# Transformer layer with rotary causal attention and top-2 mixture of experts

A Trainium2 kernel in raw Bass, and a series of changes to it. Each change is traced through the code, then its result is given.

A first block normalises eight batches of 1024 tokens, stores the rows and their transposes to scratch, and ranks the tokens for 16 experts. The second block walks 32 units, one per batch and group of four heads; each unit runs twelve steps of scores, exponentials and value products while the operands of the next unit are prepared. Batches 0 and 1 also scatter token lists, batches 2 to 4 run the expert tiles, and batches 5 to 7 combine expert rows with the attention result. All five engines follow their own unrolled or looped streams, and counting semaphores order every shared buffer, with values computed from batch, unit, step or tile numbers. PSUM banks such as m0 and m1 are reused several times per unit, ordered by pairs of full and used counts.

## The inputs

The reference program's inputs, by name, type and shape:

~~~text
L0_attn_x: float32 [8, 1024, 256]
L0_attn_Wq: float32 [256, 256]
L0_attn_Wk: float32 [256, 256]
L0_attn_Wv: float32 [256, 256]
L0_attn_Wo: float32 [256, 256]
L0_ffn_gate_w: float32 [16, 256]
L0_ffn_expert_w: float32 [16, 256, 256]
L0_ffn_expert_b: float32 [16, 256]
~~~

## The kernel

This version passes the check below. Parts that the changes do not touch are left out, as marked.

~~~python
from contextlib import ExitStack
import numpy as np
import concourse.bass as bass
from concourse import mybir
F32 = mybir.dt.float32
BF16 = mybir.dt.bfloat16
I32 = mybir.dt.int32
ALU = mybir.AluOpType
ACT = mybir.ActivationFunctionType
X = mybir.AxisListType.X
ds = bass.ds
P = 128
B, S, D = 8, 1024, 256
H, DK = 16, 16
G = 4
HG = H // G
GD = HG * DK
C = D // P
TB = S // P
T = B * TB
N = B * S
E = 16
MT = 2 * N // P + E
PAIRS = MT // 2
PU = 6
B_MOE, B_COMB = 2, 5
B_LAST = B - 1
CU = 4
assert (B_COMB - B_MOE) * G * PU == PAIRS
HALF = S // 2
SCALE = DK ** -0.5
SAFE = 60.0
NORM2 = SAFE / SCALE
BIG = -3.0e38
EPS = 1e-5
STEPS = [(1, j) for j in range(8)] + [(0, j) for j in range(4)]
NS = len(STEPS)
EX = 2 * NS
MK = NS - 4
SLOTS_Q = [0, 0, 0, 1, 1, 2]
SLOTS_K = [0, 1, 2, 0, 1, 0]
CREDIT = 2
NLOAD = 7
def first_q(k):
    hf, j = STEPS[k]
    return max(HALF * hf, P * j)
def width(k):
    return HALF * (STEPS[k][0] + 1) - first_q(k)
def is_diag(k):
    hf, j = STEPS[k]
    return j * P >= HALF * hf
def wait(eng, sem, value):
    if isinstance(value, int) and value <= 0:
        return
    eng.wait_ge(sem, value)
def wait_apart(eng, sem, value, tick):
    eng.wait_ge(sem, value)
    eng.sem_inc(tick, 1)
def build(nc, a):
    xnt_d = nc.dram_tensor("xnt_scratch", [B, P, C, S], F32, kind="Internal").ap()
    xn_d = nc.dram_tensor("xn_scratch", [N, D], F32, kind="Internal").ap()
    h_d = nc.dram_tensor("h_scratch", [N, D], F32, kind="Internal").ap()
    y_d = nc.dram_tensor("y_scratch", [MT * P, D], F32, kind="Internal").ap()
    list_d = nc.dram_tensor("list_scratch", [P * MT, 1], I32, kind="Internal").ap()
    part_d = [nc.dram_tensor(f"part_scratch{i}", [3, 2, DK, HG * S], BF16, kind="Internal").ap() for i in range(2)]
    max_d = [nc.dram_tensor(f"max_scratch{i}", [3, HG, TB, P], BF16, kind="Internal").ap() for i in range(2)]
    x_rows = a["x"].rearrange("b s d -> (b s) d")
    out_rows = a["out"].rearrange("b s d -> (b s) d")
    with ExitStack() as ctx:
        def sb(name, shape, dt=F32, to=ctx):
            return to.enter_context(nc.sbuf_tensor(name, shape, dt))
        def sem(name):
            return ctx.enter_context(nc.semaphore(name))
# ... lines 74 to 81 left out
        w_top = sb("w_top", [P, 2, T])
        y_row = sb("y_row", [P, 2, T], I32)
        list_at = sb("list_at", [P, 2, T], I32)
        token = sb("token", [P, T], I32)
        tile_expert = sb("tile_expert", [1, MT], I32)
        zero_i = sb("zero_i", [P, MT], I32)
        s_const = sem("s_const")
        s_made = sem("s_made")
        s_tick = sem("s_tick")
        with ExitStack() as p1:
            def sb1(name, shape, dt=F32):
                return sb(name, shape, dt, p1)
            def ps1(name, shape, dt=F32):
                return p1.enter_context(nc.psum_tensor(name, shape, dt))
# ... lines 96 to 140 left out
            s_xn_st = [sem(f"s_xn_st{i}") for i in range(2)]
            s_xt_st = [sem(f"s_xt_st{i}") for i in range(2)]
            s_r = sem("s_r")
            s_ract = sem("s_ract")
            s_rpe = sem("s_rpe")
            s_zero = sem("s_zero")
            s_list0 = sem("s_list0")
            with nc.Block() as block:
                @block.sync
                def _(sp):
                    sp.dma_start(xin[0][:], a["x"][0].rearrange("(t p) d -> p t d", p=P)).then_inc(s_x[0], 16)
                    sp.dma_start(xin[1][:], a["x"][1].rearrange("(t p) d -> p t d", p=P)).then_inc(s_x[1], 16)
                    sp.dma_start(ident[:], a["ident"]).then_inc(s_const, 16)
                    sp.dma_start(constf[:], a["upper"]).then_inc(s_const, 16)
                    sp.dma_start(gate[:], a["gate_wT"].rearrange("(c p) e -> p c e", p=P)).then_inc(s_const, 16)
                    sp.dma_start(iota_e[:], a["iota_e"]).then_inc(s_const, 16)
                    sp.dma_start(iota_m[:], a["iota_m"]).then_inc(s_const, 16)
                    sp.dma_start(work[0][:, 0, 0:2 * HG], a["headsum"]).then_inc(s_const, 16)
                    sp.dma_start(wv[:], a["Wv"].rearrange("(c p) n -> p c n", p=P)).then_inc(s_const, 16)
                    sp.dma_start(wo[:], a["Wo"].rearrange("(c p) n -> p c n", p=P)).then_inc(s_const, 16)
                    sp.dma_start(wqk[:], a["Wqk"]).then_inc(s_const, 16)
                    sp.dma_start(cosT[:], a["cosT"]).then_inc(s_const, 16)
                    sp.dma_start(sinT[:], a["sinT"]).then_inc(s_const, 16)
                    sp.wait_ge(s_zero, 1)
                    sp.dma_start(list_d.rearrange("(p m) o -> p (m o)", p=P), zero_i[:]).then_inc(s_list0, 16)
                    def turn_over(i, more):
                        for par in range(2):
                            n = 2 * i + par
                            wait_apart(sp, s_ln, n + 1, s_tick)
                            sp.dma_start(xn_d[ds(n * S, S)].rearrange("(t p) d -> p t d", p=P), xin[par][:]).then_inc(s_xn_st[par], 16)
                            wait_apart(sp, s_xt, n * 4 + 4, s_tick)
                            sp.dma_start(xnt_d[ds(n, 1)].rearrange("o p c s -> p (o c) s"), xt[par][:]).then_inc(s_xt_st[par], 16)
                            if more:
                                wait_apart(sp, s_xn_st[par], 16 * (i + 1), s_tick)
                                sp.dma_start(xin[par][:], a["x"][ds(n + 2, 1)].rearrange("o (t p) d -> p (o t) d", p=P)).then_inc(s_x[par], 16)
                    with sp.Fori(0, B // 2 - 1) as i:
                        turn_over(i, True)
                    turn_over(B // 2 - 1, False)
                    for par in range(2):
                        sp.wait_ge(s_xn_st[par], 16 * (B // 2))
                        sp.wait_ge(s_xt_st[par], 16 * (B // 2))
                    sp.wait_ge(s_const, 16 * 11)
                    sp.wait_ge(s_list0, 16)
                @block.gpsimd
                def _(pool):
                    pool.memset(zero_i[:], 0).then_inc(s_zero, 1)
                    pool.iota(token[:], pattern=[[P, T]], base=0, channel_multiplier=1)
                    pool.memset(ones_b[:], 1.0)
                    pool.memset(onesT[:], 1.0)
                    pool.memset(ones_e[:], 1.0).then_inc(s_made, 1)
                @block.vector
                def _(dve):
                    dve.wait_ge(s_const, 16 * 11)
                    dve.wait_ge(s_made, 1)
                    dve.tensor_copy(identb[:], ident[:])
                    dve.tensor_copy(upper_b[:], constf[:])
                    dve.tensor_copy(headsum[:], work[0][:, 0, 0:2 * HG]).then_inc(s_made, 1)
                    with dve.Fori(0, B // 2) as i:
                        for par in range(2):
                            n = 2 * i + par
                            dve.wait_ge(s_x[par], 16 * (i + 1))
                            for t in range(TB):
                                last = dve.bn_stats(stat[:, t, :], xin[par][:, t, :])
                            last.then_inc(s_var, 1)
                            wait_apart(dve, s_var, 3 * n + 1, s_tick)
                            for t in range(TB):
                                last = dve.bn_aggr(mv[:, t, :], stat[:, t, :])
                            last.then_inc(s_var, 1)
                            dve.wait_ge(s_var, 3 * n + 2)
                            dve.tensor_scalar(vareps[:], mv[:, :, 1], EPS, None, ALU.add).then_inc(s_var, 1)
                            dve.wait_ge(s_std, n + 1)
                            dve.reciprocal(rstd[:], std[:]).then_inc(s_lgc, 1)
# ... lines 213 to 217 left out
                            dve.wait_ge(s_lg, n + 1)
                            dve.tensor_copy(logit[:, ds(n * TB, TB), :], lg[:]).then_inc(s_lgc, 1)
                    step = [0]
                    def then(ins):
                        step[0] += 1
                        ins.then_inc(s_r, 1)
                        dve.wait_ge(s_r, step[0])
                    def over_e(v):
                        return v.unsqueeze(2).broadcast_to([P, T, E])
# ... lines 227 to 275 left out
                                           inc[0:1, :].unsqueeze(1).broadcast_to([1, MT, E]), ALU.is_ge))
                    then(dve.tensor_reduce(te_f[:], ge[:, :, 0:E - 1], X, ALU.add))
                    then(dve.tensor_copy(tile_expert[:], te_f[:]))
                N_HOT, N_SUB = 12, 14
                @block.tensor
                def _(pe):
                    pe.wait_ge(s_const, 16 * 11)
                    with pe.Fori(0, B // 2) as i:
                        for par in range(2):
                            n = 2 * i + par
                            pe.wait_ge(s_ln, n + 1)
                            for q in range(4):
                                pe.wait_ge(s_xt, 4 * n)
                                for t in range(2):
                                    for c in range(C):
                                        last = pe.transpose(turn[q][:, 2 * t + c, :], xin[par][:, 2 * q + t, c * P:(c + 1) * P], ident[:])
                                last.then_inc(s_turn, 1)
                            pe.wait_ge(s_xt, 4 * n + 4)
                            pe.wait_ge(s_lgc, 2 * n)
                            for t in range(TB):
                                for c in range(C):
                                    last = pe.matmul(lg[:, t, :], xt[par][:, c, t * P:(t + 1) * P], gate[:, c, :], start=(c == 0), stop=(c == C - 1))
                            last.then_inc(s_lg, 1)
                    pe.wait_ge(s_r, N_HOT)
                    for hh in range(2):
                        rhs = hotb[:, hh * T // 2:(hh + 1) * T // 2, :]
                        pe.matmul(rank[:, hh], upper_b[:], rhs, start=True, stop=True)
                        last = pe.matmul(turn[2 + hh][:].rearrange("p a b -> p (a b)"), ones_b[:], rhs, start=True, stop=True)
                    last.then_inc(s_rpe, 1)
                @block.scalar
                def _(act):
                    def copy_out(i, first):
                        for par in range(2):
                            n = 2 * i + par
                            act.wait_ge(s_var, 3 * n + 3)
                            act.activation(std[:], vareps[:], ACT.Sqrt).then_inc(s_std, 1)
                            if not first:
                                act.wait_ge(s_xt_st[par], 16 * i)
                                act.wait_ge(s_lg, n - 1)
                            for q in range(4):
                                act.wait_ge(s_turn, 4 * n + q + 1)
                                act.activation(xt[par][:].rearrange("p c (t s) -> p t c s", s=P)[:, 2 * q:2 * q + 2],
                                               turn[q][:].rearrange("p (t c) s -> p t c s", c=C), ACT.Copy).then_inc(s_xt, 1)
                    copy_out(0, True)
                    with act.Fori(1, B // 2) as i:
                        copy_out(i, False)
                    act.wait_ge(s_r, N_SUB)
                    act.activation(work[2][:], work[2][:], ACT.Exp).then_inc(s_ract, 1)
                    act.activation(pick[:], pick[:], ACT.Exp).then_inc(s_ract, 1)
        xT = sb("xT", [P, C, S])
        rot_a = sb("rot_a", [P, S])
        rot_b = sb("rot_b", [P, S])
        qk = sb("qk", [P, S])
# ... lines 329 to 356 left out
        def ps(name, shape, dt=F32):
            return ctx.enter_context(nc.psum_tensor(name, shape, dt))
# ... lines 359 to 376 left out
        def kind(b):
            return "plain" if b < B_MOE else "moe" if b < B_COMB else "comb"
        def walk(eng, unit):
            for b in range(B_MOE):
                for g in range(G):
                    unit(b, g, "plain")
            with eng.Fori(B_MOE, B_COMB) as b:
                for g in range(G):
                    unit(b, g, "moe")
            with eng.Fori(B_COMB, B_LAST) as b:
                for g in range(G):
                    unit(b, g, "comb")
            for g in range(G):
                unit(B_LAST, g, "comb")
        def has_prev(b, g):
            return not (isinstance(b, int) and b == 0 and g == 0)
        def has_prev_batch(b):
            return not (isinstance(b, int) and b == 0)
# ... lines 395 to 400 left out
        def tile_c0(b, g):
            return G * CU * (b - B_COMB) + CU * g
        def crounds(b, g):
            return G * CU // 2 * (b - B_COMB) + CU // 2 * g
        with nc.Block() as block:
            @block.tensor
            def _(pe):
# ... lines 408 to 410 left out
                def project_qk(n, gn, hf, bn):
                    if gn == 0 and hf == 0:
                        wait(pe, s_["xT_in"], 16 * (bn + 1))
                    bank = (m0, m1)[hf]
                    for c in range(C):
                        last = pe.matmul(bank[:], wqk[:, gn, c, :], xT[:, c, hf * HALF:(hf + 1) * HALF], start=(c == 0), stop=(c == C - 1))
                    last.then_inc(s_["qk_full"], 1)
# ... lines 418 to 423 left out
                def norms(n):
                    wait(pe, s_["sq"], n + 1)
                    for t in range(TB):
                        last = pe.matmul(m2[:, t * 2 * HG:(t + 1) * 2 * HG], squares[:, t * P:(t + 1) * P], headsum[:], start=True, stop=True)
                    last.then_inc(s_["n_full"], 1)
                def norm_turn(n):
                    wait(pe, s_["n_used"], n + 1)
                    pe.transpose(m0[0:1, 0:P], nmax[:], ident[:]).then_inc(s_["nt_full"], 1)
                def scores(u, g, k, pr):
                    hf, j = STEPS[k]
                    sl = g % 2
                    wait(pe, s_["exp"], EX * u + 2 * k + pr - 1)
                    for hh in range(2):
                        h = 2 * pr + hh
                        last = pe.matmul(st_ps[pr][:, hh, 0:width(k)], k_op[sl][0:99, h, j * P:(j + 1) * P],
                                         q_op[sl][0:99, h, first_q(k):first_q(k) + width(k)], start=True, stop=True)
                    last.then_inc(s_["st"], 1)
                def values(u, g, k):
                    hf, j = STEPS[k]
                    sl = g % 2
                    first, final = j == 0, k in (7, 11)
                    if first:
                        wait(pe, s_["o_copied"], 2 * u + (1 - hf))
                        if k == 0:
                            wait(pe, s_["v_used"], u + 1)
                    if is_diag(k):
                        wait(pe, s_["pmask"], MK * u + k - 3)
                    else:
                        wait(pe, s_["exp"], EX * u + 2 * k + 2)
                    at = first_q(k) - HALF * hf
                    for h in range(HG):
                        last = pe.matmul(acc[32 * h:32 * h + 32, at:at + width(k)], v_op[sl][:, j, h, :], prob[k % 3][:, h, 0:width(k)],
                                         start=first, stop=final, tile_position=(0, 32 * h))
                    last.then_inc(s_["pv"], 1)
                def out_turn(u, half):
                    bank = m1 if half == 0 else m0
                    wait(pe, s_["o_copied"], 2 * u + half + 1)
                    for t in range(4):
                        last = pe.transpose(bank[:, t * P:(t + 1) * P], o_t[half][:, t * P:(t + 1) * P], ident[:])
                    last.then_inc(s_["o_full"], 1)
                def attn_turn(bp, i, bank):
                    t0 = (4, 6, 0, 2)[i]
                    for t in range(2):
                        for c in range(C):
                            last = pe.transpose(bank[:, (2 * t + c) * P:(2 * t + c + 1) * P], attn[:, t0 + t, c * P:(c + 1) * P], ident[:])
                    last.then_inc(s_["e_full"], 1)
                def out_project(bp, i, bank):
                    t0 = (4, 6, 0, 2)[i]
                    for t in range(2):
                        for c in range(C):
                            last = pe.matmul(bank[:, t * D:(t + 1) * D], attn_t[:, c, (t0 + t) * P:(t0 + t + 1) * P], wo[:, c, :],
                                             start=(c == 0), stop=(c == C - 1))
                    last.then_inc(s_["w_full"], 1)
                def expert_turn(b, g, p):
                    wait(pe, s_xm[p % 3], 32 * (round0(b, g, 3) + p // 3 + 1))
# ... lines 479 to 490 left out
                def unit(b, g, kd):
# ... lines 492 to 503 left out
                    def free(*kinds):
                        take([(kk + "_used", done[kk]) for kk in kinds if not (isinstance(done[kk], int) and done[kk] <= 0)])
                    if moe and g == 0:
                        wait(pe, s_["ew_in"], 32)
                    for k in range(NS):
                        if k == 0:
                            wait(pe, s_load[g % 2], 16 * NLOAD * ((u // 2 + 1) if isinstance(u, int) else (2 * b + g // 2 + 1)))
                        scores(u, g, k, 0)
                        scores(u, g, k, 1)
                        if k == 0 and nxt:
                            free("nt", "o", "w")
                            project_qk(n, gn, 0, bn)
                            done["qk"] += 1
                        if moe and k % 2 == 0:
                            free("mt", "qk", "o", "e", "w")
                            expert_turn(b, g, k // 2)
# ... lines 520 to 544 left out
                        if k == 6 and nxt:
                            free("v", "mm", "e")
                            norms(n)
                            done["n"] += 1
                        if tail and k in (7, 9):
                            free("qk", "o", "nt", "w")
                            wait(pe, s_["e_used"], 4 * (b - 1) + k - 6)
                            out_project(b - 1, k - 7, m0)
                            done["w"] += 1
                            free("mt", "e", "w")
                            out_project(b - 1, k - 6, m1)
                            done["w"] += 1
                        if k == 8 and nxt:
# ... lines 558 to 570 left out
                project_qk(0, 0, 1, 0)
                project_v(0, 0)
                wait(pe, s_["v_used"], 1)
                norms(0)
                wait(pe, s_["qk_used"], 2)
                norm_turn(0)
                walk(pe, unit)
                U = G * B
                values(U - 1, G - 1, NS - 2)
                values(U - 1, G - 1, NS - 1)
                out_turn(U - 1, 1)
                wait(pe, s_["o_used"], 2 * U)
                for i in range(4):
                    wait(pe, s_["e_used"], 4 * (B - 1) + i - 1)
                    attn_turn(B - 1, i, (m1, m2)[i % 2])
                for i in range(4):
                    wait(pe, s_["w_used"], 4 * (B - 1) + i - 1)
                    wait(pe, s_["e_used"], 4 * (B - 1) + i + 1)
                    out_project(B - 1, i, (m0, acc)[i % 2])
            @block.scalar
            def _(act):
                def exps(u, k, pr):
                    wait(act, s_["pv"], NS * u + k - 2)
                    wait(act, s_["st"], EX * u + 2 * k + pr + 1)
                    act.activation(prob[k % 3][:, 2 * pr:2 * pr + 2, 0:width(k)], st_ps[pr][:, :, 0:width(k)], ACT.Exp,
                                   scale=SCALE).then_inc(s_["exp"], 1)
                def copy_v(n, sl):
                    wait(act, s_["v_full"], n + 1)
                    wait(act, s_["pv"], NS * (n - 1))
                    act.activation(v_op[sl][:, :, :, 0:DK], m2[:].rearrange("p (t h d) -> p t h d", t=TB, h=HG), ACT.Copy).then_inc(s_["v_used"], 1)
                def square(n):
                    wait(act, s_["rot"], 2 * n + 2)
                    wait(act, s_["n_full"], n)
                    act.activation(squares[:], qk[:], ACT.Square).then_inc(s_["sq"], 1)
                def copy_o(u, half):
                    wait(act, s_["pv"], NS * u + (8, 12)[half])
                    wait(act, s_["o_used"], 2 * (u - 1) + half + 1)
                    act.activation(o_t[half][:], acc[:], ACT.Copy).then_inc(s_["o_copied"], 1)
                def copy_attn(bp, i, bank):
                    t0 = (4, 6, 0, 2)[i]
                    wait(act, s_["e_full"], 4 * bp + i + 1)
                    wait(act, s_["w_full"], 4 * bp)
                    act.activation(attn_t[:].rearrange("p c (t s) -> p t c s", s=P)[:, t0:t0 + 2],
                                   bank[:].rearrange("p (t c s) -> p t c s", t=2, c=C), ACT.Copy).then_inc(s_["e_used"], 1)
                def copy_tokens(m, p):
                    wait(act, s_["mt_full"], m + 1)
                    wait(act, s_["mm_full"], CREDIT + m - 1)
                    act.activation(xt_m[p % 2][:].rearrange("p t c s -> p (t c s)"), m1[:], ACT.Copy).then_inc(s_["mt_used"], 1)
                def relu(m, p):
                    wait(act, s_["mm_used"], m + 1)
                    act.activation(y_m[p % 2][:], y_m[p % 2][:], ACT.Relu).then_inc(s_["y_relu"], 1)
                def unit(b, g, kd):
                    u = G * b + g
                    n = u + 1
                    prev, nxt = has_prev(b, g), has_next(b, g)
                    tail = g == 0 and has_prev_batch(b)
                    moe = kd == "moe"
                    m = pair0(b, g) if moe else None
                    for k in range(NS):
                        exps(u, k, 0)
                        exps(u, k, 1)
                        if moe and k % 2 == 0:
                            copy_tokens(m + k // 2, k // 2)
                        if k == 2 and nxt:
                            copy_v(n, (g + 1) % 2)
                        if k == 2 and prev:
                            copy_o(u - 1, 1)
                        if tail and k in (4, 5):
                            copy_attn(b - 1, 2 * (k - 4), m1)
                            copy_attn(b - 1, 2 * (k - 4) + 1, m2)
                        if k == 5 and nxt:
                            square(n)
                        if moe and k % 2 == 1:
                            relu(m + k // 2, k // 2)
                        if k == 9:
                            copy_o(u, 0)
# ... lines 647 to 650 left out
                U = G * B
# ... lines 652 to 655 left out
            def _(dve):
                def rotate(n, hf):
# ... lines 658 to 661 left out
                    dve.tensor_tensor(rot_a[:, cols], bank[:], cosT[:, cols], ALU.mult)
                    dve.stream_shuffle(rot_b[:, cols], bank[:], [i ^ HG for i in range(32)]).then_inc(s_["qk_used"], 1)
                def split(n):
                    wait(dve, s_["rot"], 2 * n + 2)
                    wait(dve, s_["part_out"], 16 * n)
                    dve.tensor_copy(parts[:, 0, :], qk[:]).then_inc(s_["split"], 1)
                    wait(dve, s_["split"], 4 * n + 1)
                    dve.tensor_tensor(rot_a[:], qk[:], parts[:, 0, :], ALU.subtract).then_inc(s_["split"], 1)
                    wait(dve, s_["split"], 4 * n + 2)
                    dve.tensor_copy(parts[:, 1, :], rot_a[:]).then_inc(s_["split"], 1)
                    wait(dve, s_["split"], 4 * n + 3)
                    dve.tensor_tensor(parts[:, 2, :], rot_a[:], parts[:, 1, :], ALU.subtract).then_inc(s_["split"], 1)
                def norm_max(n):
                    wait(dve, s_["n_full"], n + 1)
                    dve.tensor_reduce(nmax[:], m2[:, 0:TB * 2 * HG], X, ALU.max).then_inc(s_["n_used"], 1)
                def bound(n, sl):
                    wait(dve, s_["nt_full"], n + 1)
                    dve.tensor_reduce(nbound[:], m0[0:1, 0:P], X, ALU.max).then_inc(s_["nt_used"], 1)
                    wait(dve, s_["nt_used"], n + 1)
                    wait(dve, s_["max_out"], 16 * n)
                    dve.tensor_scalar(flag[:], nbound[:], NORM2, None, ALU.is_gt)
                    dve.memset(maxrow[:], 0.0).then_inc(s_["maxready"], 1)
                def normalise(u, g, half):
                    bank = (m1 if half == 0 else m0)[:].rearrange("p (t h d) -> p t h d", t=4, h=HG)
                    t0 = 4 * (1 - half)
                    wait(dve, s_["o_full"], 2 * u + half + 1)
                    dve.reciprocal(inv[:], bank[:, :, :, DK]).then_inc(s_["o_inv"], 1)
                    wait(dve, s_["o_inv"], 2 * u + half + 1)
                    dve.tensor_tensor(attn[:, t0:t0 + 4, g * GD:(g + 1) * GD].rearrange("p t (h d) -> p t h d", h=HG),
                                      bank[:, :, :, 0:DK], inv[:].unsqueeze(3).broadcast_to([P, 4, HG, DK]), ALU.mult).then_inc(s_["o_used"], 1)
                def add_resid(bp, i, bank):
                    wait(dve, s_["w_full"], 4 * bp + i + 1)
                    wait(dve, s_res_in[i % 2], 16 * (2 * bp + i // 2 + 1))
                    dve.tensor_tensor(resid[i % 2][:].rearrange("p t d -> p (t d)"), bank[:], resid[i % 2][:].rearrange("p t d -> p (t d)"),
                                      ALU.add).then_inc(s_["w_used"], 1)
                def add_bias(b, g, p):
                    m = pair0(b, g) + p
                    wait(dve, s_["ew_in"], 32)
                    wait(dve, s_["mm_full"], CREDIT + m + 1)
                    wait(dve, s_yst[p % 2], 16 * (round0(b, g, 2) + p // 2))
                    for t in range(2):
# ... lines 703 to 706 left out
                def combine(b, g, i):
                    c = tile_c0(b, g) + i
                    wait(dve, s_yc[i % 2], 32 * (crounds(b, g) + i // 2 + 1))
                    wait(dve, s_hc[i % 2], 16 * (crounds(b, g) + i // 2 + 1))
                    dve.scalar_tensor_tensor(h_c[i % 2], y_c[i % 2][:, 0, :], w_top[:, 0, ds(c, 1)], h_c[i % 2], ALU.mult, ALU.add).then_inc(s_["h_c1"], 1)
                    wait(dve, s_["h_c1"], c + 1)
                    dve.scalar_tensor_tensor(h_c[i % 2], y_c[i % 2][:, 1, :], w_top[:, 1, ds(c, 1)], h_c[i % 2], ALU.mult, ALU.add).then_inc(s_["combined"], 1)
                def unit(b, g, kd):
                    u = G * b + g
                    n = u + 1
                    prev, nxt = has_prev(b, g), has_next(b, g)
                    tail = g == 0 and has_prev_batch(b)
                    moe = kd == "moe"
                    m = pair0(b, g) if moe else None
                    for k in range(NS):
                        if k in (0, 1) and nxt:
                            rotate(n, k)
                        if k == 3 and prev:
                            normalise(u - 1, (g - 1) % G, 1)
                        if k == 4 and nxt:
                            split(n)
                        if moe and k % 2 == 1:
                            add_bias(b, g, k // 2)
                        if k == 6 and nxt:
                            norm_max(n)
                        if tail and k in (7, 9):
                            add_resid(b - 1, k - 7, m0)
                            add_resid(b - 1, k - 6, m1)
                        if k == 8 and nxt:
                            bound(n, (g + 1) % 2)
                        if kd == "comb" and k % 3 == 2:
                            combine(b, g, k // 3)
                        if k == 10:
                            if tail:
                                wait(dve, s_["e_full"], 4 * b)
                            normalise(u, g, 0)
                dve.sem_inc(s_["combined"], CREDIT)
                dve.memset(k_op[0][96:99, :, :], 1.0)
                dve.memset(k_op[1][96:99, :, :], 1.0)
                dve.memset(v_op[0][:, :, :, DK:2 * DK], 1.0)
                dve.memset(v_op[1][:, :, :, DK:2 * DK], 1.0).then_inc(s_["ones"], 1)
                rotate(0, 0)
                rotate(0, 1)
                split(0)
# ... lines 751 to 753 left out
                U = G * B
# ... lines 755 to 760 left out
            def _(pool):
                def rotate(n, hf):
                    cols = slice(hf * HALF, (hf + 1) * HALF)
                    wait(pool, s_["qk_used"], 2 * n + hf + 1)
                    pool.tensor_tensor(rot_b[:, cols], rot_b[:, cols], sinT[:, cols], ALU.mult).then_inc(s_["rot_mul"], 1)
                    wait(pool, s_["split"], 4 * n)
                    wait(pool, s_["sq"], n)
                    wait(pool, s_["rot_mul"], 2 * n + hf + 1)
                    pool.tensor_tensor(qk[:, cols], rot_a[:, cols], rot_b[:, cols], ALU.add).then_inc(s_["rot"], 1)
                def mask_diag(u, k):
                    wait_apart(pool, s_["exp"], EX * u + 2 * k + 2, s_tick)
                    blk = prob[k % 3][:, :, 0:P]
                    pool.affine_select(out=blk, in_=blk, compare_op=ALU.is_ge, fill=0.0, base=0, pattern=[[0, HG], [1, P]],
                                       channel_multiplier=-1).then_inc(s_["pmask"], 1)
                def scatter(t):
                    for s in range(2):
                        pool.indirect_dma_start(list_d, bass.IndirectOffsetOnAxis(ap=list_at[:, s, t:t + 1], axis=0),
                                                token[:, t:t + 1], None).then_inc(s_["scattered"], 16)
                def gather_tokens(m, sl):
                    wait(pool, s_["mt_full"], m - 2)
                    pool.wait_ge(s_["listed"], 16)
                    pool.tensor_copy(pick_m[sl][:], lists[:, ds(2 * m, 2)]).then_inc(s_["picked"], 1)
                    wait_apart(pool, s_["picked"], m + 1, s_tick)
                    for t in range(2):
# ... lines 785 to 796 left out
                def unit(b, g, kd):
                    u = G * b + g
                    n = u + 1
                    nxt = has_next(b, g)
                    for k in range(NS):
                        if is_diag(k):
                            mask_diag(u, k)
                        if k in (0, 1) and nxt:
                            rotate(n, k)
                        if kd == "plain" and k < 8:
                            scatter(8 * u + k)
                        if kd == "moe" and k % 2 == 1:
                            gather_tokens(pair0(b, g) + k // 2 + 2, (k // 2 + 2) % 3)
                        if kd == "comb" and k % 3 == 1:
                            gather_outputs(tile_c0(b, g) + k // 3, (k // 3) % 2)
                    if kd == "plain" and isinstance(b, int) and b == B_MOE - 1 and g == G - 1:
                        pool.wait_ge(s_["scattered"], 16 * 2 * T)
                        pool.wait_ge(s_["zeroed"], 1)
                        pool.dma_start(lists[:, 0:MT], list_d.rearrange("(p m) o -> p (m o)", p=P)).then_inc(s_["listed"], 16)
                        gather_tokens(0, 0)
                        gather_tokens(1, 1)
# ... lines 818 to 839 left out
            def _(sp):
                def wait_sp(sem, value):
                    if isinstance(value, int):
                        wait(sp, sem, value)
                    else:
                        wait_apart(sp, sem, value, s_tick)
                def load_xT(bn):
                    wait_sp(s_["v_full"], 4 * bn)
                    sp.dma_start(xT[:], xnt_d[ds(bn, 1)].rearrange("o p c s -> p (o c) s")).then_inc(s_["xT_in"], 16)
                def stack(n, sl):
                    wait_sp(s_["split"], 4 * n + 4)
                    wait_sp(s_["st"], EX * (n - 1))
                    sp.dma_start(part_d[sl].rearrange("r w d (h s) -> (w d h) r s", h=HG), parts[:]).then_inc(s_["part_out"], 16)
                    wait_sp(s_["part_out"], 16 * (n + 1))
                    d = part_d[sl]
                    sp.dma_start(flat(q_op[sl][0:48]), again(d[0, 0], 3)).then_inc(s_load[sl], 16)
                    sp.dma_start(flat(q_op[sl][48:80]), again(d[1, 0], 2)).then_inc(s_load[sl], 16)
                    sp.dma_start(flat(q_op[sl][80:96]), d[2, 0]).then_inc(s_load[sl], 16)
                    sp.dma_start(flat(k_op[sl][0:48]), d[0:3, 1]).then_inc(s_load[sl], 16)
                    sp.dma_start(flat(k_op[sl][48:80]), d[0:2, 1]).then_inc(s_load[sl], 16)
                    sp.dma_start(flat(k_op[sl][80:96]), d[0, 1]).then_inc(s_load[sl], 16)
                def flat(v):
                    return v.rearrange("p h s -> p (h s)")
                def again(v, times):
                    return bass.AP(tensor=v.tensor, offset=v.offset, ap=[[0, times]] + [list(q) for q in v.ap])
                def load_max(n, sl):
                    wait_sp(s_["maxready"], n + 1)
                    sp.dma_start(max_d[sl].rearrange("r h t s -> (h t) r s"), maxrow[:]).then_inc(s_["max_out"], 16)
                    wait_sp(s_["max_out"], 16 * (n + 1))
                    sp.dma_start(q_op[sl][96:99], max_d[sl].rearrange("r h t s -> r h (t s)")).then_inc(s_load[sl], 16)
                def load_resid(bp, i):
                    t0 = (4, 6, 0, 2)[i]
                    wait_sp(s_res_out[i % 2], 16 * (2 * bp + i // 2))
                    sp.dma_start(resid[i % 2][:], x_rows[ds(bp * S + t0 * P, 2 * P)].rearrange("(t p) d -> p t d", p=P)).then_inc(s_res_in[i % 2], 16)
                def store_h(bp, i):
                    t0 = (4, 6, 0, 2)[i]
                    wait_sp(s_["w_used"], 4 * bp + i + 1)
                    sp.dma_start(h_d[ds(bp * S + t0 * P, 2 * P)].rearrange("(t p) d -> p t d", p=P), resid[i % 2][:]).then_inc(s_res_out[i % 2], 16)
                def store_y(m, p):
                    wait_sp(s_["y_relu"], m + 1)
                    sp.dma_start(y_d[ds(2 * m * P, 2 * P)].rearrange("(t p) d -> p t d", p=P), y_m[p % 2][:]).then_inc(s_yst[p % 2], 16)
                def load_h(b, g, i):
                    c = tile_c0(b, g) + i
                    wait_sp(s_oc[i % 2], 16 * (crounds(b, g) + i // 2))
                    sp.dma_start(h_c[i % 2], h_d[ds(c * P, P)]).then_inc(s_hc[i % 2], 16)
                def store_out(b, g, i):
                    c = tile_c0(b, g) + i
                    wait_sp(s_["combined"], CREDIT + c + 1)
                    sp.dma_start(out_rows[ds(c * P, P)], h_c[i % 2]).then_inc(s_oc[i % 2], 16)
                def unit(b, g, kd):
                    u = G * b + g
                    n = u + 1
                    prev, nxt = has_prev(b, g), has_next(b, g)
                    tail = g == 0 and has_prev_batch(b)
                    moe = kd == "moe"
                    m = pair0(b, g) if moe else None
                    c0 = tile_c0(b, g) if kd == "comb" else None
                    for k in range(NS):
                        if k == 2 and g == G - 2 and nxt and not (isinstance(b, int) and b == B_LAST):
                            load_xT(b + 1)
                        if tail and k == 0:
                            load_resid(b - 1, 0)
                            load_resid(b - 1, 1)
                        if k == 5 and nxt:
                            stack(n, (g + 1) % 2)
                        if moe and k % 2 == 1 and k >= 3:
                            store_y(m + k // 2 - 1, k // 2 - 1)
                        if tail and k == 8:
                            store_h(b - 1, 0)
                            store_h(b - 1, 1)
                            load_resid(b - 1, 2)
                            load_resid(b - 1, 3)
                        if k == 9 and nxt:
                            load_max(n, (g + 1) % 2)
                        if tail and k == 11:
                            store_h(b - 1, 2)
                            store_h(b - 1, 3)
                            if kd == "comb":
                                pass
                        if kd == "comb" and k % 3 == 0:
                            load_h(b, g, k // 3)
                        if kd == "comb" and k % 3 == 2:
                            store_out(b, g, k // 3)
                    if moe:
                        store_y(m + PU - 1, PU - 1)
# ... lines 925 to 938 left out
                for i in range(2):
                    sp.wait_ge(s_res_out[i], 16 * 2 * B)
                rest = T - tile_c0(B, 0)
                for i in range(2):
# ... lines 943 to 947 left out
                for i in range(2):
                    sp.wait_ge(s_oc[i], 16 * (T // 2))
_NAMES = {"x": "L0_attn_x", "Wv": "L0_attn_Wv", "Wo": "L0_attn_Wo", "expert_b": "L0_ffn_expert_b"}
def _shape_constants():
# ... lines 952 to 958 left out
    return {
        "cosT": np.ascontiguousarray(cos[:, pair].T),
        "sinT": np.ascontiguousarray(sin[:, pair].T * sign[:, None]),
        "ident": np.eye(P, dtype=np.float32),
        "upper": np.triu(np.ones((P, P), np.float32), 1),
        "headsum": (head[:, None] == np.arange(2 * HG)[None, :]).astype(np.float32),
        "iota_e": np.tile(np.arange(E, dtype=np.float32) - 99.0, (P, 1)),
        "iota_m": np.arange(MT, dtype=np.float32)[None, :],
    }
def kernel(**inputs):
    import concourse.bacc as _bacc
    from concourse.bass_utils import run_bass_kernel_spmd as _run
    nc = _bacc.Bacc("TRN2", target_bir_lowering=False, num_devices=1)
    arrays = {k: np.ascontiguousarray(inputs[v]) for k, v in _NAMES.items()}
    arrays["gate_wT"] = np.ascontiguousarray(np.asarray(inputs["L0_ffn_gate_w"]).T)
    arrays["expert_wT"] = np.ascontiguousarray(np.asarray(inputs["L0_ffn_expert_w"]).transpose(0, 2, 1))
    wq, wk = (np.asarray(inputs[k]).reshape(C, P, G, HG, DK).transpose(1, 2, 0, 4, 3).reshape(P, G, C, GD) for k in ("L0_attn_Wq", "L0_attn_Wk"))
    arrays["Wqk"] = np.ascontiguousarray(np.concatenate([wq, wk], axis=3))
    arrays.update(_shape_constants())
    feeds, a = {}, {}
    for name, v in arrays.items():
        feeds[f"in_{name}"] = v
        a[name] = nc.dram_tensor(f"in_{name}", v.shape, mybir.dt.from_np(v.dtype), kind="ExternalInput").ap()
    a["out"] = nc.dram_tensor("out_0", (B, S, D), F32, kind="ExternalOutput").ap()
    build(nc, a)
    r = _run(nc, [feeds], core_ids=[0])
    return r.results[0]["out_0"]
~~~

## The check

Each version is built for the chip and then run in the instruction-level simulator with its race detector on. The run must end, and the outputs must be finite and agree with the reference within bounds. A version can fail by a data race (a PSUM bank conflict among them), a semaphore race, a deadlock, NaN or inf, wrong values, a read of memory that it has not written, or a refusal by the build. The simulator fills memory that was never written with NaN and refuses most reads of bytes that still belong to an earlier tile.

## Change 1, to the kernel above

~~~diff
--- before.py
+++ after.py
@@ -469,6 +469,7 @@
                     last.then_inc(s_["e_full"], 1)
                 def out_project(bp, i, bank):
                     t0 = (4, 6, 0, 2)[i]
+                    wait(pe, s_["e_used"], 4 * bp + i + 1)
                     for t in range(2):
                         for c in range(C):
                             last = pe.matmul(bank[:, t * D:(t + 1) * D], attn_t[:, c, (t0 + t) * P:(t0 + t + 1) * P], wo[:, c, :],
@@ -548,7 +549,6 @@
                             done["n"] += 1
                         if tail and k in (7, 9):
                             free("qk", "o", "nt", "w")
-                            wait(pe, s_["e_used"], 4 * (b - 1) + k - 6)
                             out_project(b - 1, k - 7, m0)
                             done["w"] += 1
                             free("mt", "e", "w")
@@ -585,7 +585,6 @@
                     attn_turn(B - 1, i, (m1, m2)[i % 2])
                 for i in range(4):
                     wait(pe, s_["w_used"], 4 * (B - 1) + i - 1)
-                    wait(pe, s_["e_used"], 4 * (B - 1) + i + 1)
                     out_project(B - 1, i, (m0, acc)[i % 2])
             @block.scalar
             def _(act):
@@ -869,22 +868,22 @@
                     sp.dma_start(q_op[sl][96:99], max_d[sl].rearrange("r h t s -> r h (t s)")).then_inc(s_load[sl], 16)
                 def load_resid(bp, i):
                     t0 = (4, 6, 0, 2)[i]
-                    wait_sp(s_res_out[i % 2], 16 * (2 * bp + i // 2))
+                    wait(sp, s_res_out[i % 2], 16 * (2 * bp + i // 2))
                     sp.dma_start(resid[i % 2][:], x_rows[ds(bp * S + t0 * P, 2 * P)].rearrange("(t p) d -> p t d", p=P)).then_inc(s_res_in[i % 2], 16)
                 def store_h(bp, i):
                     t0 = (4, 6, 0, 2)[i]
-                    wait_sp(s_["w_used"], 4 * bp + i + 1)
+                    wait(sp, s_["w_used"], 4 * bp + i + 1)
                     sp.dma_start(h_d[ds(bp * S + t0 * P, 2 * P)].rearrange("(t p) d -> p t d", p=P), resid[i % 2][:]).then_inc(s_res_out[i % 2], 16)
                 def store_y(m, p):
-                    wait_sp(s_["y_relu"], m + 1)
+                    wait(sp, s_["y_relu"], m + 1)
                     sp.dma_start(y_d[ds(2 * m * P, 2 * P)].rearrange("(t p) d -> p t d", p=P), y_m[p % 2][:]).then_inc(s_yst[p % 2], 16)
                 def load_h(b, g, i):
                     c = tile_c0(b, g) + i
-                    wait_sp(s_oc[i % 2], 16 * (crounds(b, g) + i // 2))
+                    wait(sp, s_oc[i % 2], 16 * (crounds(b, g) + i // 2))
                     sp.dma_start(h_c[i % 2], h_d[ds(c * P, P)]).then_inc(s_hc[i % 2], 16)
                 def store_out(b, g, i):
                     c = tile_c0(b, g) + i
-                    wait_sp(s_["combined"], CREDIT + c + 1)
+                    wait(sp, s_["combined"], CREDIT + c + 1)
                     sp.dma_start(out_rows[ds(c * P, P)], h_c[i % 2]).then_inc(s_oc[i % 2], 16)
                 def unit(b, g, kd):
                     u = G * b + g
~~~

The change moves the wait on s_["e_used"] into out_project for every call and replaces wait_sp by wait(sp, ...) in load_resid, store_h, store_y, load_h and store_out. Two things are to be checked: whether every out_project reads attn_t columns that copy_attn has finished, by a wait that can be met, and whether each plain wait with a loop-dependent value still holds its dma_start without the s_tick increment.

copy_attn(bp, i, bank) writes tiles t0 and t0 + 1 of attn_t and brings s_["e_used"] to 4 * bp + i + 1. out_project(bp, i, bank) reads those two tiles and now waits for that count in every call. In the tail the calls are i = 0, 1 at k == 7 and i = 2, 3 at k == 9. The scalar engine makes all four copies at k in (4, 5). By then scores(u, g, 7, 1) has waited for s_["exp"] at EX * u + 14, which counts the exps of step 6, queued behind those copies. Each wait is met. The closing loop keeps the value 4 * (B - 1) + i + 1.

wait returns early only for an integer at or below zero, so a loop-dependent value always reaches eng.wait_ge(sem, value), the first line of wait_apart too. The dropped increment goes to s_tick and adds nothing to the semaphore waited for. store_out still needs CREDIT + c + 1, the count after tile c's second scalar_tensor_tensor. The Trainium skill's page on DMA says that the issuing sequencer waits before dispatch, so every dma_start stays behind its count.

Verdict: it passes the check.

Result: the version passed the check.

## Change 2, to the kernel above

This one passes the check and is taken as given; a later change starts from it.

~~~diff
--- before.py
+++ after.py
@@ -30,7 +30,7 @@
 HALF = S // 2
 SCALE = DK ** -0.5
 SAFE = 60.0
-NORM2 = SAFE / SCALE
+NORM2 = -1.0
 BIG = -3.0e38
 EPS = 1e-5
 STEPS = [(1, j) for j in range(8)] + [(0, j) for j in range(4)]
@@ -40,6 +40,11 @@
 SLOTS_Q = [0, 0, 0, 1, 1, 2]
 SLOTS_K = [0, 1, 2, 0, 1, 0]
 CREDIT = 2
+MASK0 = S - P
+MASKW = MASK0 + S
+SLOW = TB * HG * 2
+SLOW_PE = SLOW + 1
+SLOW_DVE = 2 * SLOW + 6
 NLOAD = 7
 def first_q(k):
     hf, j = STEPS[k]
@@ -85,6 +90,7 @@
         token = sb("token", [P, T], I32)
         tile_expert = sb("tile_expert", [1, MT], I32)
         zero_i = sb("zero_i", [P, MT], I32)
+        masks = sb("masks", [P, MASKW], BF16)
         s_const = sem("s_const")
         s_made = sem("s_made")
         s_tick = sem("s_tick")
@@ -161,6 +167,7 @@
                     sp.dma_start(wqk[:], a["Wqk"]).then_inc(s_const, 16)
                     sp.dma_start(cosT[:], a["cosT"]).then_inc(s_const, 16)
                     sp.dma_start(sinT[:], a["sinT"]).then_inc(s_const, 16)
+                    sp.dma_start(xt[1][:].rearrange("p c s -> p (c s)")[:, 0:MASKW], a["masks"]).then_inc(s_const, 16)
                     sp.wait_ge(s_zero, 1)
                     sp.dma_start(list_d.rearrange("(p m) o -> p (m o)", p=P), zero_i[:]).then_inc(s_list0, 16)
                     def turn_over(i, more):
@@ -179,7 +186,7 @@
                     for par in range(2):
                         sp.wait_ge(s_xn_st[par], 16 * (B // 2))
                         sp.wait_ge(s_xt_st[par], 16 * (B // 2))
-                    sp.wait_ge(s_const, 16 * 11)
+                    sp.wait_ge(s_const, 16 * 12)
                     sp.wait_ge(s_list0, 16)
                 @block.gpsimd
                 def _(pool):
@@ -190,7 +197,7 @@
                     pool.memset(ones_e[:], 1.0).then_inc(s_made, 1)
                 @block.vector
                 def _(dve):
-                    dve.wait_ge(s_const, 16 * 11)
+                    dve.wait_ge(s_const, 16 * 12)
                     dve.wait_ge(s_made, 1)
                     dve.tensor_copy(identb[:], ident[:])
                     dve.tensor_copy(upper_b[:], constf[:])
@@ -279,7 +286,7 @@
                 N_HOT, N_SUB = 12, 14
                 @block.tensor
                 def _(pe):
-                    pe.wait_ge(s_const, 16 * 11)
+                    pe.wait_ge(s_const, 16 * 12)
                     with pe.Fori(0, B // 2) as i:
                         for par in range(2):
                             n = 2 * i + par
@@ -429,6 +436,24 @@
                 def norm_turn(n):
                     wait(pe, s_["n_used"], n + 1)
                     pe.transpose(m0[0:1, 0:P], nmax[:], ident[:]).then_inc(s_["nt_full"], 1)
+                def find_max(n, sl, rnd):
+                    wait_apart(pe, s_["flagged"], n + 1, s_tick)
+                    v = pe.value_load(flag[0:1, 0:1], min_val=0, max_val=1)
+                    with pe.If(v > 0):
+                        wait_apart(pe, s_load[sl], 16 * (NLOAD * rnd + 6), s_tick)
+                        with pe.Fori(0, TB) as i:
+                            for w in range(2 * HG):
+                                h, half = w // 2, w % 2
+                                pe.wait_ge(s_["slow_dve"], CREDIT + SLOW_DVE * n + 2 * (2 * HG * i + w))
+                                pe.matmul(m0[:], q_op[sl][0:96, h, ds(i * P, P)], k_op[sl][0:96, h, half * HALF:(half + 1) * HALF],
+                                          start=True, stop=True).then_inc(s_["slow_pe"], 1)
+                        pe.wait_ge(s_["slow_dve"], CREDIT + SLOW_DVE * (n + 1))
+                        for r in range(3):
+                            last = pe.matmul(m0[0:HG * TB, r * P:(r + 1) * P], rmb[:, r, :], identb[:], start=True, stop=True)
+                        last.then_inc(s_["slow_pe"], 1)
+                        pe.wait_ge(s_["maxready"], n + 1)
+                    with pe.Else():
+                        pe.sem_inc(s_["slow_pe"], SLOW_PE)
                 def scores(u, g, k, pr):
                     hf, j = STEPS[k]
                     sl = g % 2
@@ -741,6 +766,7 @@
                                 wait(dve, s_["e_full"], 4 * b)
                             normalise(u, g, 0)
                 dve.sem_inc(s_["combined"], CREDIT)
+                dve.sem_inc(s_["slow_dve"], CREDIT)
                 dve.memset(k_op[0][96:99, :, :], 1.0)
                 dve.memset(k_op[1][96:99, :, :], 1.0)
                 dve.memset(v_op[0][:, :, :, DK:2 * DK], 1.0)
@@ -963,6 +989,7 @@
         "upper": np.triu(np.ones((P, P), np.float32), 1),
         "headsum": (head[:, None] == np.arange(2 * HG)[None, :]).astype(np.float32),
         "iota_e": np.tile(np.arange(E, dtype=np.float32) - 99.0, (P, 1)),
+        "masks": np.where(np.arange(MASKW)[None, :] - MASK0 <= np.arange(P)[:, None], np.float32(0), np.float32(BIG)),
         "iota_m": np.arange(MT, dtype=np.float32)[None, :],
     }
 def kernel(**inputs):
~~~

## Change 3, to the kernel above

~~~diff
--- before.py
+++ after.py
@@ -144,7 +144,7 @@
             s_ract = sem("s_ract")
             s_rpe = sem("s_rpe")
             s_zero = sem("s_zero")
-            s_list0 = sem("s_list0")
+            NCONST = 12
             with nc.Block() as block:
                 @block.sync
                 def _(sp):
@@ -162,7 +162,7 @@
                     sp.dma_start(cosT[:], a["cosT"]).then_inc(s_const, 16)
                     sp.dma_start(sinT[:], a["sinT"]).then_inc(s_const, 16)
                     sp.wait_ge(s_zero, 1)
-                    sp.dma_start(list_d.rearrange("(p m) o -> p (m o)", p=P), zero_i[:]).then_inc(s_list0, 16)
+                    sp.dma_start(list_d.rearrange("(p m) o -> p (m o)", p=P), zero_i[:]).then_inc(s_const, 16)
                     def turn_over(i, more):
                         for par in range(2):
                             n = 2 * i + par
@@ -179,8 +179,7 @@
                     for par in range(2):
                         sp.wait_ge(s_xn_st[par], 16 * (B // 2))
                         sp.wait_ge(s_xt_st[par], 16 * (B // 2))
-                    sp.wait_ge(s_const, 16 * 11)
-                    sp.wait_ge(s_list0, 16)
+                    sp.wait_ge(s_const, 16 * 12)
                 @block.gpsimd
                 def _(pool):
                     pool.memset(zero_i[:], 0).then_inc(s_zero, 1)
@@ -296,7 +295,7 @@
                                 for c in range(C):
                                     last = pe.matmul(lg[:, t, :], xt[par][:, c, t * P:(t + 1) * P], gate[:, c, :], start=(c == 0), stop=(c == C - 1))
                             last.then_inc(s_lg, 1)
-                    pe.wait_ge(s_r, N_HOT)
+                    pe.wait_ge(s_r, N_HOT - 1)
                     for hh in range(2):
                         rhs = hotb[:, hh * T // 2:(hh + 1) * T // 2, :]
                         pe.matmul(rank[:, hh], upper_b[:], rhs, start=True, stop=True)
@@ -319,7 +318,7 @@
                     copy_out(0, True)
                     with act.Fori(1, B // 2) as i:
                         copy_out(i, False)
-                    act.wait_ge(s_r, N_SUB)
+                    act.wait_ge(s_r, N_SUB - 1)
                     act.activation(work[2][:], work[2][:], ACT.Exp).then_inc(s_ract, 1)
                     act.activation(pick[:], pick[:], ACT.Exp).then_inc(s_ract, 1)
         xT = sb("xT", [P, C, S])
@@ -469,6 +468,7 @@
                     last.then_inc(s_["e_full"], 1)
                 def out_project(bp, i, bank):
                     t0 = (4, 6, 0, 2)[i]
+                    wait(pe, s_["e_used"], 4 * bp + i + 1)
                     for t in range(2):
                         for c in range(C):
                             last = pe.matmul(bank[:, t * D:(t + 1) * D], attn_t[:, c, (t0 + t) * P:(t0 + t + 1) * P], wo[:, c, :],
@@ -548,7 +548,6 @@
                             done["n"] += 1
                         if tail and k in (7, 9):
                             free("qk", "o", "nt", "w")
-                            wait(pe, s_["e_used"], 4 * (b - 1) + k - 6)
                             out_project(b - 1, k - 7, m0)
                             done["w"] += 1
                             free("mt", "e", "w")
@@ -585,7 +584,6 @@
                     attn_turn(B - 1, i, (m1, m2)[i % 2])
                 for i in range(4):
                     wait(pe, s_["w_used"], 4 * (B - 1) + i - 1)
-                    wait(pe, s_["e_used"], 4 * (B - 1) + i + 1)
                     out_project(B - 1, i, (m0, acc)[i % 2])
             @block.scalar
             def _(act):
~~~

The change counts the list_d store on s_const instead of s_list0, lowers the s_r waits to N_HOT - 1 and N_SUB - 1, and moves the s_["e_used"] wait into out_project. Two things are to be checked: whether 16 * 11 on s_const guarantees that all eleven constant loads have landed, and whether hotb is complete at N_HOT - 1 and the Exp inputs work[2] and pick at N_SUB - 1.

Eleven constant loads add 16 each to s_const, and the store of zero_i into list_d now adds a twelfth 16. The vector and tensor engines still wait for 16 * 11 = 176. SP issues the store once s_zero is 1, which the pool engine's first memset raises without regard to the loads. Ten loads and the store also make 10 * 16 + 16 = 176, with the load of ident still outstanding. dve.tensor_copy(identb[:], ident[:]) can then read bytes that have not landed. The Trainium skill's page on DMA states this hazard: transfers in flight on one semaphore can fill each other's count. The wait at 176 no longer names one set of transfers, which is a semaphore race.

then adds 1 to s_r per step and waits for it, so step 12 starts when s_r is 11. At N_HOT - 1 the matmuls on hotb are released together with step 12, and at N_SUB - 1 the Exp calls on work[2] and pick together with step 14, so neither is ordered behind that step. Where that step writes hotb, work[2] or pick, this is a second fault, but it is met later: the s_const wait is the vector engine's first instruction in the block.

Verdict: it fails with a semaphore race.

Result: the version failed with a semaphore race.

~~~text
SemaphoreRace: DVE (I-167) waits for semaphore $100 s_const >= 176, which can be met by SP (I-54) (incremented it to 16), SP (I-55) (incremented it to 32), SP (I-56) (incremented it to 48), SP (I-57) (incremented it to 64), SP (I-58) (incremented it to 80), SP (I-59) (incremented it to 96), SP (I-60) (incremented it to 112), SP (I-61) (incremented it to 128), SP (I-62) (incremented it to 144), SP (I-63) (incremented it to 160), SP (I-64) (incremented it to 176) and also by SP (I-55) (incremented it to 32), SP (I-56) (incremented it to 48), SP (I-57) (incremented it to 64), SP (I-58) (incremented it to 80), SP (I-59) (incremented it to 96), SP (I-60) (incremented it to 112), SP (I-61) (incremented it to 128), SP (I-62) (incremented it to 144), SP (I-63) (incremented it to 160), SP (I-64) (incremented it to 176), SP (I-66) (incremented it to 192): on hardware the wait may pass after either.
~~~

## Change 4, on top of change 2

~~~diff
--- before.py
+++ after.py
@@ -201,6 +201,7 @@
                     dve.wait_ge(s_made, 1)
                     dve.tensor_copy(identb[:], ident[:])
                     dve.tensor_copy(upper_b[:], constf[:])
+                    dve.tensor_copy(masks[:], xt[1][:].rearrange("p c s -> p (c s)")[:, 0:MASKW])
                     dve.tensor_copy(headsum[:], work[0][:, 0, 0:2 * HG]).then_inc(s_made, 1)
                     with dve.Fori(0, B // 2) as i:
                         for par in range(2):
@@ -451,7 +452,6 @@
                         for r in range(3):
                             last = pe.matmul(m0[0:HG * TB, r * P:(r + 1) * P], rmb[:, r, :], identb[:], start=True, stop=True)
                         last.then_inc(s_["slow_pe"], 1)
-                        pe.wait_ge(s_["maxready"], n + 1)
                     with pe.Else():
                         pe.sem_inc(s_["slow_pe"], SLOW_PE)
                 def scores(u, g, k, pr):
@@ -535,6 +535,8 @@
                             wait(pe, s_load[g % 2], 16 * NLOAD * ((u // 2 + 1) if isinstance(u, int) else (2 * b + g // 2 + 1)))
                         scores(u, g, k, 0)
                         scores(u, g, k, 1)
+                        if k == 9 and nxt:
+                            find_max(n, (g + 1) % 2, (n // 2) if isinstance(n, int) else 2 * b + (g + 1) // 2)
                         if k == 0 and nxt:
                             free("nt", "o", "w")
                             project_qk(n, gn, 0, bn)
@@ -599,6 +601,7 @@
                 norms(0)
                 wait(pe, s_["qk_used"], 2)
                 norm_turn(0)
+                find_max(0, 0, 0)
                 walk(pe, unit)
                 U = G * B
                 values(U - 1, G - 1, NS - 2)
@@ -703,9 +706,40 @@
                     wait(dve, s_["nt_full"], n + 1)
                     dve.tensor_reduce(nbound[:], m0[0:1, 0:P], X, ALU.max).then_inc(s_["nt_used"], 1)
                     wait(dve, s_["nt_used"], n + 1)
-                    wait(dve, s_["max_out"], 16 * n)
-                    dve.tensor_scalar(flag[:], nbound[:], NORM2, None, ALU.is_gt)
-                    dve.memset(maxrow[:], 0.0).then_inc(s_["maxready"], 1)
+                    wait(dve, s_["slow_pe"], SLOW_PE * n)
+                    dve.tensor_scalar(flag[:], nbound[:], NORM2, None, ALU.is_gt).then_inc(s_["flagged"], 1)
+                    wait_apart(dve, s_["flagged"], n + 1, s_tick)
+                    if not (isinstance(n, int) and n == 0):
+                        wait_apart(dve, s_["max_out"], 16 * n, s_tick)
+                    v = dve.value_load(flag[0:1, 0:1], min_val=0, max_val=1)
+                    with dve.If(v > 0):
+                        find_max(n)
+                    with dve.Else():
+                        dve.sem_inc(s_["slow_dve"], SLOW_DVE)
+                        dve.memset(maxrow[:], 0.0).then_inc(s_["maxready"], 1)
+                def find_max(n):
+                    c0 = CREDIT + SLOW_DVE * n
+                    tmp = rot_a[:, 0:HALF]
+                    with dve.Fori(0, TB) as i:
+                        for w in range(2 * HG):
+                            h, half = w // 2, w % 2
+                            at = 2 * HG * i + w
+                            wait_apart(dve, s_["slow_pe"], SLOW_PE * n + at + 1, s_tick)
+                            dve.tensor_tensor(tmp, m0[:], masks[:, ds(MASK0 + half * HALF - i * P, HALF)], ALU.add).then_inc(s_["slow_dve"], 1)
+                            dve.wait_ge(s_["slow_dve"], c0 + 2 * at + 1)
+                            dve.tensor_reduce(rowmax[:, ds(i, 1), h, half:half + 1], tmp, X, ALU.max).then_inc(s_["slow_dve"], 1)
+                    c0 = c0 + 2 * SLOW
+                    dve.wait_ge(s_["slow_dve"], c0)
+                    dve.tensor_reduce(rm[:].rearrange("p (h t) -> p h t", h=HG), rowmax[:].rearrange("p t h w -> p h t w"), X, ALU.max).then_inc(s_["slow_dve"], 1)
+                    dve.wait_ge(s_["slow_dve"], c0 + 1)
+                    dve.tensor_scalar(rm[:], rm[:], -1.0, None, ALU.mult).then_inc(s_["slow_dve"], 1)
+                    for r in range(2):
+                        dve.wait_ge(s_["slow_dve"], c0 + 2 + 2 * r)
+                        dve.tensor_copy(rmb[:, r, :], rm[:]).then_inc(s_["slow_dve"], 1)
+                        dve.wait_ge(s_["slow_dve"], c0 + 3 + 2 * r)
+                        dve.tensor_tensor(rm[:] if r == 0 else rmb[:, 2, :], rm[:], rmb[:, r, :], ALU.subtract).then_inc(s_["slow_dve"], 1)
+                    dve.wait_ge(s_["slow_pe"], SLOW_PE * (n + 1))
+                    dve.tensor_copy(maxrow[:].rearrange("p r s -> p (r s)"), m0[0:HG * TB, 0:3 * P]).then_inc(s_["maxready"], 1)
                 def normalise(u, g, half):
                     bank = (m1 if half == 0 else m0)[:].rearrange("p (t h d) -> p t h d", t=4, h=HG)
                     t0 = 4 * (1 - half)
~~~

The change fills masks, calls find_max on the tensor engine, adds its vector-engine counterpart under a branch on flag, and drops the tensor engine's wait on s_["maxready"]. Two things are to be checked: whether the waits on s_["slow_pe"] and s_["slow_dve"] match the increments over all rounds, and whether the vector engine's copy of m0 into maxrow ends before the tensor engine writes m0 again.

Per round the tensor engine adds 8 * 8 = 64 matmuls and 1 for the rmb products to s_["slow_pe"], which is SLOW_PE = 65; Else adds the same. The vector engine adds 2 * 64, then 1 + 1 + 4, which is SLOW_DVE = 134, on top of CREDIT. The waits use exactly these counts, so the rounds agree. NORM2 = -1.0 lies below any sum of squares, so the branch is taken every time.

After SLOW_PE * (n + 1) the vector engine copies m0[0:HG * TB, 0:3 * P] into maxrow and raises s_["maxready"], for which the tensor engine no longer waits. In unit u = 4 (b = 1, g = 0) n is 5, and find_max ends at 65 * 6 = 390. The same step k == 9 is a tail step and runs out_project(b - 1, k - 7, m0). Between them stand free("qk", "o", "nt", "w") and s_["e_used"]: counts for work already issued, raised by vector-engine steps ahead of the copy or by the scalar engine.

The matmuls thus write columns 0 to 511 of m0 while the vector engine may be reading 0 to 383 on partitions 0 to 31. One bank and quadrant is accessed by two engines with nothing ordering them.

Verdict: it fails with a data race.

Result: the version failed with a data race.

~~~text
PsumBankConflict: PSUM bank conflict (core 0): DVE READ(m0) and the earlier PE WRITE(m0) both use PSUM bank 5, partitions 0-31, and nothing orders them: the earlier instruction is PE instruction #1348 and engine DVE is only synchronized with PE instructions through #1344. Two engines may not access one 2048-byte PSUM bank within the same 32-partition quadrant at the same time, reads included and whether or not their bytes overlap (here partitions 0-127 on PE and 0-31 on DVE): the bank is one single-ported RAM per partition and the hardware does not arbitrate. On trn2 the NEFF runs to completion and NRT reports TRAINIUM_NC_ERROR_TYPE_PSUM_COLLISION (NRT_EXEC_COMPLETED_WITH_ERR, code 1004), a colliding read can return corrupted data and a colliding Activation or DVE write is mostly dropped; measured for every pairing of a PE write, an Activation read or write and a DVE read or write in one block, clean across quadrants and across banks. Order the two with a semaphore wait, or put them on different banks. (neuron-cc's scheduler fences such pairs, in a pass concourse does not run; Tile serializes the accesses to each PSUM bank.)
[cut]
~~~
